# A change to a kernel

A Trainium2 kernel in Tile for eight cores. Each change is traced through the code before it is run; then its result is given, and at the end why.

## The inputs

From the reference program:

~~~python
kernel_name = 'mk_early_fusion_d1_tok_img1024_r4_fcc297'
~~~

The reference program's inputs, by name, type and shape, before any split over the cores:

~~~text
x: bfloat16 [32, 96, 96, 3]
txt: bfloat16 [32, 77, 256]
L0_tok_W: bfloat16 [256, 768]
L0_tok_b: bfloat16 [256]
L0_attn_Wq: bfloat16 [256, 256]
L0_attn_Wk: bfloat16 [256, 256]
L0_attn_Wv: bfloat16 [256, 256]
L0_attn_Wo: bfloat16 [256, 256]
L0_ffn_phi_w: bfloat16 [2048, 256]
L0_ffn_phi_b: bfloat16 [2048]
L0_ffn_expert_w: bfloat16 [64, 256, 256]
L0_ffn_expert_b: bfloat16 [64, 256]
~~~

## The kernel

This version passes the check below. Parts that the changes do not touch are left out, as marked.

~~~python
import numpy as np
import ml_dtypes
import concourse.bass as bass
import concourse.tile as tile
from concourse import mybir
BF = mybir.dt.bfloat16
F32 = mybir.dt.float32
ACTF = mybir.ActivationFunctionType
ALU = mybir.AluOpType
AX = mybir.AxisListType
GROUPS = [list(range(8))]
CORES = ("core_a", "core_b", "hbm")
NB = 4
T = 113
NP = 36
C = 256
NH = 16
DH = 16
# ... lines 19 to 24 stand in the diff
        "txt": (CORES, None, None),
        "L0_ffn_expert_w": (CORES, None, None),
        "L0_ffn_expert_b": (CORES, None),
    }
def _constants():
    bf = ml_dtypes.bfloat16
    ident = np.eye(128, dtype=np.float32)
    rot = np.zeros((128, 128), np.float32)
# ... lines 33 to 35 left out
    sel = (np.arange(128)[:, None] % 32 == np.arange(128)[None, :] % 32).astype(np.float32)
    inv = 1.0 / 10000.0 ** (np.arange(0, DH, 2, dtype=np.float32) / DH)
    freqs = np.arange(T, dtype=np.float32)[:, None] * inv[None, :]
    cos = np.repeat(np.cos(freqs), 2, axis=1).T
# ... lines 40 to 59 stand in the diff
    def run(self):
        ops, by = self.ops, self.by
        users = {o["name"]: [] for o in ops}
        for o in ops:
# ... lines 64 to 74 stand in the diff
                banks += g[1]
                gives.remove(g)
            picked = None
            nxt = []
# ... lines 79 to 95 stand in the diff
                t = min(n for n in nxt if n > t + 1e-9)
# ... lines 97 to 112 stand in the diff
    out = outs[0]
    x, txt = ins["x"], ins["txt"]
# ... lines 115 to 123 stand in the diff
        wk = es.enter_context(tc.sbuf_pool(name="wk", bufs=4))
        wb = es.enter_context(tc.sbuf_pool(name="wb", bufs=2))
        pb = es.enter_context(tc.psum_pool(name="pb", bufs=8))
        def gb():
            return pb.tile([128, 512], F32, name="ps", tag="b")
        def gp(shape, dt=F32):
            return pb.tile(shape, dt, name="ps", tag="b")
# ... lines 131 to 137 stand in the diff
        wraw = sb("wraw", [128, 4, 2, 256])
# ... lines 139 to 286 stand in the diff
        CT = sb("CT", [128, NB, 16, T])
        xsE = phr[:].rearrange("p t d -> p (t d)").rearrange("p (j u d) -> p j u d", j=8, u=2)
        xgE = ph2[:].rearrange("p t d -> p (t d)")[:, 0:4096].rearrange("p (j f) -> p j f", j=8)
        xs = [sb("xs%d" % u, [128, 8, 256]) for u in range(2)]
        xg = [sb("xg%d" % u, [128, 8, 256]) for u in range(2)]
        XT = sb("XT", [128, 2, 2, 128])
        xc = sb("xc", [128, 2, 256], F32)
        mv3 = sb("mv3", [128, 2, 2], F32)
        rs3 = sb("rs3", [128, 2], F32)
        xt = sb("xt", [128, 2, 256])
        ys = sb("ys", [128, 2, 256])
# ... lines 298 to 310 stand in the diff
                    for r in (r0, r0 + 1):
                        R["A", b, r] = gb()
                    for mp in range(4):
                        for r in (r0, r0 + 1):
                            nc.tensor.matmul(
                                R["A", b, r][0:T, mp * T:(mp + 1) * T],
                                qm[r * 32:(r + 1) * 32, mp // 2, mp % 2, b, :], kT[r * 32:(r + 1) * 32, mp // 2, b, :], start=True, stop=True)
                return fn
            def Am(r):
                def fn(e):
                    nc.vector.tensor_reduce(
# ... lines 322 to 330 stand in the diff
                for mp in range(4):
                    nc.tensor.transpose(pm[:, mp, 0:T], nmPs[b][:, mp].rearrange("p r c -> p (r c)"), ident[0:T, 0:T])
# ... lines 333 to 340 stand in the diff
                for r in range(4):
                    R["C", b, r] = gb()
                for r in range(4):
                    nc.tensor.matmul(R["C", b, r][0:T, 0:452], onesm[r * 32:(r + 1) * 32, 0:T], nmT[r * 32:(r + 1) * 32].rearrange("p m t -> p (m t)"), start=True, stop=False)
                for m in range(2):
                    for r in range(4):
                        nc.tensor.matmul(
                            R["C", b, r][0:T, m * 226:m * 226 + 226].rearrange("p (a t) -> p a t", a=2),
                            kT[r * 32:(r + 1) * 32, m, b, :], qm[r * 32:(r + 1) * 32, m, :, b, :], start=False, stop=(m == 1))
            def Cx(r):
# ... lines 351 to 359 stand in the diff
                for h in range(NH):
                    nc.tensor.matmul(po[:, h, :], R["pT", b][:, ((h % 8) // 2) * 4 + (h // 8) * 2 + h % 2, :], va[:, b, h, :], start=True, stop=True)
            def Dr(e):
                nc.vector.reciprocal(rsA[:, b, :], R["D", b][:, :, DH])
# ... lines 364 to 372 stand in the diff
                onf = R["on", b][:].rearrange("p h d -> p (h d)")
                for k in range(2):
                    nc.tensor.transpose(ps[:, k, 0:T], onf[:, k * 128:(k + 1) * 128], ident[0:T, 0:T])
# ... lines 376 to 383 stand in the diff
                for k in range(2):
                    nc.tensor.matmul(ps[:], R["oT", b][:, k, :], wT[:, k, 5, :], start=(k == 0), stop=(k == 1))
            def Fh(e):
                nc.vector.tensor_tensor(h2[:, b, :], R["F", b][:], hbf[:, b, :], ALU.add)
            def Fs(e):
                R["st", b] = wk.tile([T, 6], F32, name="st2")
                R["mv", b] = wk.tile([T, 2], F32, name="mv2")
                nc.vector.bn_stats(R["st", b][:], h2[:, b, :])
                nc.vector.bn_aggr(R["mv", b][:], R["st", b][:])
            def Fl(e):
                R["rs", b] = wk.tile([T, 1], F32, name="rs2")
                nc.scalar.activation(R["rs", b][:], R["mv", b][:, 1:2], ACTF.Ln, bias=epsc[0:T, :])
# ... lines 396 to 406 stand in the diff
                for k in range(2):
# ... lines 408 to 415 stand in the diff
                    R["H", b, u] = ps
                    for k in range(2):
                        nc.tensor.matmul(ps[0:T, :], x2T[:, k, b, :], phT[:, k, u * 512:(u + 1) * 512], start=(k == 0), stop=(k == 1))
                return fn
            def He(u):
                def fn(e):
                    if u == 0:
                        R["Ee", b] = wb.tile([T, 8, PS, 8], BF, name="E")
                    nc.scalar.activation(
                        R["Ee", b][:, u * 2:(u + 1) * 2].rearrange("p j s n -> p j n s"),
# ... lines 426 to 433 stand in the diff
                        R["t1", b] = wb.tile([T, 8, 16, 8], BF, name="t1")
                    E = R["Ee", b]
                    eng = nc.gpsimd if e == "POOL" else nc.vector
                    eng.tensor_tensor(R["t1", b][:, h * 4:h * 4 + 4], E[:, h * 4:h * 4 + 4, 0:16], E[:, h * 4:h * 4 + 4, 16:32], ALU.add)
                return fn
# ... lines 439 to 449 left out
                with nc.allow_low_precision("bf16 softmax weights"):
                    nc.vector.reciprocal(R["rb", b][:].rearrange("p j n -> p (j n)"), t4[:].rearrange("p j n -> p (j n)"))
            def ID(e):
# ... lines 453 to 462 stand in the diff
                    ps = gb()
                    R["J", b, g] = ps
                    for q in range(4):
                        t = g * 4 + q
                        for k in range(2):
                            nc.tensor.matmul(ps[:, q * T:(q + 1) * T], phT[:, k, t * 128:(t + 1) * 128], x2T[:, k, b, :], start=(k == 0), stop=(k == 1))
                return fn
            def Je(g):
                def fn(e):
                    nc.scalar.activation(CT[:, b, g * 4:g * 4 + 4, :].rearrange("p g t -> p (g t)"), R["J", b, g][:, 0:452], ACTF.Exp)
                return fn
# ... lines 474 to 478 left out
            def Jl(e):
                lnC = wk.tile([128, T], F32, name="lnC")
                nc.scalar.activation(lnC[:], R["pc", b][:], ACTF.Ln)
                R["rcb", b] = wk.tile([128, T], BF, name="rcb")
                nc.scalar.activation(R["rcb", b][:], lnC[:], ACTF.Exp, scale=-1.0)
# ... lines 484 to 494 stand in the diff
                R[key, u, j2] = ps
                for jj in range(2):
# ... lines 497 to 504 stand in the diff
            for j2 in range(4):
                xtilde("XE", (0, 1, 2), u, j2, xsE[:, j2 * 2:j2 * 2 + 2, u, :], 0.9)
        for b in range(NB):
            slots(b)
# ... lines 509 to 524 stand in the diff
                nc.tensor.matmul(R["px"][:], ident, xgE[:, r, :], start=(r == 0), stop=False)
        def RL(u):
            def fn(e):
# ... lines 528 to 536 stand in the diff
                st = wk.tile([128, 6], F32, name="st3")
                nc.vector.bn_stats(st[:], xc[:, u, :])
# ... lines 539 to 546 stand in the diff
            return fn
        def Ot(e):
            nc.scalar.activation(xt[:].rearrange("p u d -> p (u d)"), xc[:].rearrange("p u d -> p (u d)"), ACTF.Tanh)
        def Op(e):
            ps = gp([128, 2, 2, 128], BF)
            R["O"] = ps
# ... lines 553 to 566 stand in the diff
                R["P", a] = ps
                for k in range(3):
                    for nl in range(4):
# ... lines 570 to 573 left out
                            nc.tensor.matmul(o, lhs, ewt[:, n, k, :], start=(k == 0), stop=False, tile_position=(0, nl * 32))
                        else:
# ... lines 576 to 590 stand in the diff
                    R["M", b] = gp([T, 256])
                for j in range(8):
                    nc.tensor.matmul(R["M", b][:], CT[:, b, 2 * j + a, :], yg[:, a, j, :], start=(a == 0 and j == 0), stop=(a == 1 and j == 7))
# ... lines 594 to 602 stand in the diff
            incs = [cc.remote_dma_broadcast_einops(og[:, b], ob[:, b], remote_sem=cc.sems[b], repeat="R p f -> S p R f") for b in range(NB)]
            for b in range(NB):
                cc.wait_inc(cc.sems[b], incs[b], acquire=[og[:, b]])
        for b in range(NB):
            nc.sync.dma_start(out.rearrange("(r b) t c -> b t r c", b=NB)[b], og[:, b])
~~~

## The check

Each version is built for the chip and then run in the instruction-level simulator with its race detector on. The run must end, and the outputs must be finite and agree with the reference within bounds. A version can fail by a data race, a semaphore race, a deadlock, NaN or inf, wrong values, a read of memory that it has not written, or a refusal by the build. The simulator fills memory that was never written with NaN and refuses most reads of bytes that still belong to an earlier tile. Tile gives a tile its slot at its first write; tiles of one tag take their slots in the order in which the code first writes them, while other ready work may be reordered; a deadlock over slots is found when the kernel is built.

## Change 1, to the kernel above

~~~diff
--- before.py
+++ after.py
@@ -19,6 +19,7 @@
 NE = 64
 PS = 32
 NS = NE * PS
+SKEW = 3.0
 def input_shard_spec():
     return {
         "x": (CORES, None, None, None),
@@ -40,20 +41,21 @@
     sin = np.repeat(np.sin(freqs), 2, axis=1).T
     cos = np.tile(cos, (8, 1))
     sin = np.tile(sin, (8, 1))
-    mats = np.concatenate([ident, rot, sel, cos, sin], axis=1).astype(bf)
     mask = np.zeros((128, 2), np.float32)
     mask[:, 0] = (np.arange(128) // 16) % 2 == 0
     mask[:, 1] = (np.arange(128) // 16) % 2 == 1
-    return mats, mask
+    return np.concatenate([ident, rot, sel, cos, sin, mask], axis=1).astype(bf)
 class Plan:
     LAT = 0.2
-    def __init__(self, banks):
+    def __init__(self, banks, filler, fill_cost):
         self.ops = []
         self.by = {}
         self.banks = banks
-    def op(self, name, eng, cost, fn, deps=(), take=0, give=0, bias=0.0):
-        o = dict(name=name, eng=eng if isinstance(eng, tuple) else (eng,), cost=cost, fn=fn, deps=[d for d in deps if d],
-                 take=take, give=give, bias=bias, idx=len(self.ops))
+        self.filler = filler
+        self.fill_cost = fill_cost
+    def op(self, name, eng, fn, deps=(), take=0, give=0, bias=0.0):
+        o = dict(name=name, eng=eng, fn=fn, deps=[d for d in deps if d], take=take, give=give, bias=bias, idx=len(self.ops))
+        assert name not in self.by, name
         self.ops.append(o)
         self.by[name] = o
         return name
@@ -64,11 +66,13 @@
             for d in o["deps"]:
                 users[d].append(o)
         rank = {}
-        for o in reversed(ops):
-            rank[o["name"]] = o["cost"] + max([self.LAT + rank[u["name"]] for u in users[o["name"]]], default=0.0)
+        def ranked(o):
+            n = o["name"]
+            if n not in rank:
+                rank[n] = min(o["eng"].values()) + max([self.LAT + ranked(u) for u in users[n]], default=0.0)
+            return rank[n]
         free, done, banks, t = {}, {}, self.banks, 0.0
-        left = list(ops)
-        left.sort(key=lambda o: (-(rank[o["name"]] + o["bias"]), o["idx"]))
+        left = sorted(ops, key=lambda o: (-(ranked(o) + o["bias"]), o["idx"]))
         gives, order = [], []
         while left:
             for g in [g for g in gives if g[0] <= t + 1e-9]:
@@ -79,17 +83,19 @@
             for o in left:
                 if any(d not in done for d in o["deps"]):
                     continue
-                ready = max([done[d][0] + (0.0 if done[d][1] in o["eng"] else self.LAT) for d in o["deps"]], default=0.0)
-                engs = [e for e in o["eng"] if e == "NET" or free.get(e, 0.0) <= t + 1e-9]
-                if ready > t + 1e-9:
-                    nxt.append(ready)
+                best = None
+                for e, c in o["eng"].items():
+                    ready = max([done[d][0] + (0.06 if done[d][1] == e else self.LAT) for d in o["deps"]], default=0.0)
+                    if e != "NET":
+                        ready = max(ready, free.get(e, 0.0))
+                    if best is None or ready + c < best[0]:
+                        best = (ready + c, ready, e)
+                if best[1] > t + 1e-9:
+                    nxt.append(best[1])
                     continue
-                if not engs:
-                    nxt.append(min(free[e] for e in o["eng"]))
+                if o["take"] > banks + 1e-9:
                     continue
-                if o["take"] > banks:
-                    continue
-                picked = (o, engs[0])
+                picked = (o, best[2])
                 break
             if picked is None:
                 nxt += [g[0] for g in gives]
@@ -97,16 +103,23 @@
                 continue
             o, e = picked
             left.remove(o)
-            cost = o["cost"]
-            done[o["name"]] = (t + cost, e)
+            end = t + o["eng"][e]
+            done[o["name"]] = (end, e)
+            if e == "PE":
+                n = int((t - free.get(e, 0.0) - 0.1) / self.fill_cost)
+                order += [(None, e)] * max(n, 0)
             if e != "NET":
-                free[e] = t + cost
+                free[e] = end
             banks -= o["take"]
             if o["give"]:
-                gives.append((t + cost + self.LAT, o["give"]))
+                gives.append((end + self.LAT, o["give"]))
             order.append((o, e))
         for o, e in order:
-            o["fn"](e)
+            if o is None:
+                self.filler()
+            else:
+                o["fn"](e)
+        self.times = {k: v[0] for k, v in done.items()}
         return max(d[0] for d in done.values())
 def kernel(tc, ins, outs):
     nc = tc.nc
@@ -115,9 +128,7 @@
     tokw, tokb = ins["L0_tok_W"], ins["L0_tok_b"]
     phi_w, phi_b = ins["L0_ffn_phi_w"], ins["L0_ffn_phi_b"]
     ew, eb = ins["L0_ffn_expert_w"], ins["L0_ffn_expert_b"]
-    mats_np, mask_np = _constants()
-    mats_d = nc.inline_tensor(mats_np, name="mats")
-    mask_d = nc.inline_tensor(mask_np, name="maskt")
+    mats_d = nc.inline_tensor(_constants(), name="mats")
     import contextlib
     with contextlib.ExitStack() as es:
         wp = es.enter_context(tc.sbuf_pool(name="wts", bufs=1))
@@ -131,7 +142,7 @@
         nc.scalar.preload_act_table_set("natural_log_exp_and_others")
         def sb(name, shape, dt=BF):
             return wp.tile(shape, dt, name=name)
-        mats = sb("mats", [128, 3 * 128 + 2 * T])
+        mats = sb("mats", [128, 3 * 128 + 2 * T + 2])
         mask = sb("mask", [128, 2], F32)
         xr = sb("xr", [96, 2, 576])
         tw = sb("tw", [128, 2, 768])
@@ -139,148 +150,242 @@
         hbf = sb("hbf", [T, NB, C])
         tb = sb("tb", [1, C])
         phr = sb("phr", [128, 16, 256])
-        pbt = sb("pbt", [128, 16])
+        pbr = sb("pbr", [16, 128])
         ewt = sb("ewt", [128, 8, 2, 256])
         ebr = sb("ebr", [1, 8, 256])
-        nc.scalar.dma_start(mats[:], mats_d[:, :])
         nc.sync.dma_start(xr[:], x.rearrange("(t b) (n q l) w c -> (b n q) t (l w c)", t=2, n=6, q=8))
-        nc.scalar.dma_start(tw[:], tokw.rearrange("(o p) k -> p o k", p=128))
+        nc.sync.dma_start(mats[:], mats_d[:, :])
+        nc.sync.dma_start(tw[:], tokw.rearrange("(o p) k -> p o k", p=128))
         nc.gpsimd.dma_start(hbf[NP:T, :, :], txt.rearrange("b t c -> t b c"))
         nc.gpsimd.dma_start(tb[:], tokb.rearrange("(o c) -> o c", o=1))
         for i, nm in enumerate(["Wq", "Wk", "Wv", "Wo"]):
             nc.sync.dma_start(wraw[:, i], ins["L0_attn_" + nm].rearrange("(o p) k -> p o k", p=128))
         nc.sync.dma_start(phr[:], phi_w.rearrange("(t p) d -> p t d", p=128))
-        nc.gpsimd.dma_start(mask[:], mask_d[:, :])
-        with nc.allow_non_contiguous_dma(reason="small bias"):
-            nc.gpsimd.dma_start(pbt[:], phi_b.rearrange("(t p) -> p t", p=128))
+        nc.gpsimd.dma_start(pbr[:], phi_b.rearrange("(t p) -> t p", p=128))
         nc.sync.dma_start(ewt[:], ew.rearrange("n (k p) h -> p n k h", p=128))
         nc.gpsimd.dma_start(ebr[:], eb.rearrange("(o n) h -> o n h", o=1))
         ident = mats[:, 0:128]
         sel = mats[:, 256:384]
         cos = mats[:, 384:384 + T]
         sin = mats[:, 384 + T:384 + 2 * T]
+        zt = sb("zt", [128, 256])
+        nc.vector.memset(zt[:], 0.0)
         ones = sb("ones", [1, 128])
         nc.vector.memset(ones[:], 1.0)
         epsc = sb("epsc", [128, 1], F32)
         nc.vector.memset(epsc[:], 1e-5)
-        evac_i = [0]
-        def evac(o, i):
-            evac_i[0] += 1
-            if evac_i[0] % 2:
+        nhalf = sb("nhalf", [128, 1], F32)
+        nc.vector.memset(nhalf[:], -0.5)
+        xT = sb("xT", [96, 2, 8, 128])
+        nc.vector.memset(xT[:, :, :, 36:64], 0.0)
+        onesm = sb("onesm", [128, T])
+        nc.vector.memset(onesm[:], 1.0)
+        x2 = sb("x2", [T, NB, C + 1])
+        nc.vector.memset(x2[:, :, C:C + 1], 1.0)
+        va = sb("va", [T, NB, NH, DH + 1])
+        nc.gpsimd.memset(va[:, :, :, DH:DH + 1], 1.0)
+        nmPs = [sb("nmP%d" % i, [T, 4, 4, 32]) for i in range(4)]
+        for i in range(4):
+            nc.gpsimd.memset(nmPs[i][:], 0.0)
+        warm = gp([128, 256])
+        R = {}
+        P = Plan(7, lambda: nc.tensor.matmul(warm[:], zt[:, 0:128], zt[:], start=True, stop=True), 0.22)
+        nop = lambda e: None
+        def copier(e, o, i):
+            if e == "DVE":
                 nc.vector.tensor_copy(o, i)
             else:
                 nc.scalar.copy(o, i)
+        for nm, t in (("xr", 2.55), ("mats", 3.0), ("tw", 4.3), ("txt", 4.8), ("w0", 5.2), ("w1", 5.6), ("w2", 6.0), ("w3", 6.4), ("phr", 9.7), ("ew", 13.2)):
+            P.op(nm, {"NET": t}, nop)
         twT = sb("twT", [96, 8, 256])
+        xs2 = sb("xs2", [96, 2, 6, 96])
+        def f_tw(half):
+            def fn(e):
+                ps = gp([96, 4, 256], BF)
+                R["tw", half] = ps
+                for q in range(4):
+                    for o in range(2):
+                        k0 = (half * 4 + q) * 96
+                        nc.tensor.transpose(ps[:, q, o * 128:(o + 1) * 128], tw[:, o, k0:k0 + 96], ident)
+            return fn
+        def f_twe(half):
+            return lambda e: copier(e, twT[:, half * 4:half * 4 + 4, :], R["tw", half][:])
+        def f_xs(t):
+            return lambda e: nc.vector.tensor_copy(xs2[:, t].rearrange("p n (l k) -> p l n k", l=2), xr[:, t].rearrange("p (l n k) -> p l n k", l=2, n=6))
+        def f_xt(t):
+            def fn(e):
+                ps = gp([96, 6, 96], BF)
+                R["xt", t] = ps
+                for n2 in range(6):
+                    nc.tensor.transpose(ps[:, n2, :], xs2[:, t, n2], ident[0:96, 0:96])
+            return fn
+        def f_xte(t, b):
+            def fn(e):
+                dst = xT[:, t, :, b * 64:b * 64 + 36].rearrange("p q (n m) -> p n m q", m=6)
+                src = R["xt", t][:].rearrange("p m (b n q) -> p b n m q", b=2, n=6)[:, b]
+                copier(e, dst, src)
+            return fn
+        def f_emb(t):
+            def fn(e):
+                ps = gp([128, 256])
+                R["emb", t] = ps
+                nc.tensor.matmul(ps[0:100, :], ones[0:1, 0:100], tb[:], start=True, stop=False)
+                for q in range(8):
+                    nc.tensor.matmul(ps[0:100, :], xT[:, t, q, 0:100], twT[:, q, :], start=False, stop=(q == 7))
+            return fn
+        def f_embe(t, b):
+            return lambda e: copier(e, hbf[0:NP, 2 * t + b, :], R["emb", t][b * 64:b * 64 + 36, :])
+        for t in range(2):
+            P.op(("xs", t), {"DVE": 0.22}, f_xs(t), ["xr"])
+            P.op(("xt", t), {"PE": 0.3}, f_xt(t), [("xs", t), "mats"], take=1)
+            for b in range(2):
+                P.op(("xte", t, b), {"DVE": 0.37, "ACT": 0.3}, f_xte(t, b), [("xt", t)], give=0.5)
         for half in range(2):
-            ps = gp([96, 4, 256], BF)
-            for q in range(4):
-                for o in range(2):
-                    k0 = (half * 4 + q) * 96
-                    nc.tensor.transpose(ps[:, q, o * 128:(o + 1) * 128], tw[:, o, k0:k0 + 96], ident)
-            evac(twT[:, half * 4:half * 4 + 4, :], ps[:])
-        xs2 = sb("xs2", [96, 2, 6, 96])
+            P.op(("tw", half), {"PE": 0.47}, f_tw(half), ["tw", "mats"], take=1)
+            P.op(("twe", half), {"DVE": 0.6, "ACT": 0.9}, f_twe(half), [("tw", half)], give=1)
         for t in range(2):
-            nc.vector.tensor_copy(xs2[:, t].rearrange("p n (l k) -> p l n k", l=2), xr[:, t].rearrange("p (l n k) -> p l n k", l=2, n=6))
-        xT = sb("xT", [96, 2, 8, 128])
-        nc.gpsimd.memset(xT[:], 0.0)
-        for t in range(2):
-            ps = gp([96, 6, 96], BF)
-            for n2 in range(6):
-                nc.tensor.transpose(ps[:, n2, :], xs2[:, t, n2], ident[0:96, 0:96])
+            P.op(("emb", t), {"PE": 1.1}, f_emb(t), [("twe", 0), ("twe", 1), ("xte", t, 0), ("xte", t, 1), "txt"], take=1)
             for b in range(2):
-                dst = xT[:, t, :, b * 64:b * 64 + 36].rearrange("p q (n m) -> p n m q", m=6)
-                src = ps[:].rearrange("p m (b n q) -> p b n m q", b=2, n=6)[:, b]
-                evac(dst, src)
-        pe_ps = gp([128, 2, 256])
-        for t in range(2):
-            for q in range(8):
-                nc.tensor.matmul(pe_ps[0:100, t, :], xT[:, t, q, 0:100], twT[:, q, :], start=(q == 0), stop=False)
-            nc.tensor.matmul(pe_ps[0:100, t, :], ones[0:1, 0:100], tb[:], start=False, stop=True)
-        hv = hbf[0:NP].rearrange("p (t b) c -> p t b c", b=2)
-        evac(hv[:, :, 0, :], pe_ps[0:36])
-        evac(hv[:, :, 1, :], pe_ps[64:100])
+                P.op(("embe", t, b), {"DVE": 0.33, "ACT": 0.27}, f_embe(t, b), [("emb", t)], give=0.5)
         wT = sb("wT", [128, 2, 6, 256])
+        def f_wr(wi, ih):
+            def fn(e):
+                ps = gp([128, 2, 256])
+                R["wr", wi, ih] = ps
+                for oh in range(2):
+                    nc.tensor.matmul(ps[:, oh, :], wraw[:, wi, oh, ih * 128:(ih + 1) * 128], mats[:, 0:256], start=True, stop=True)
+            return fn
+        def f_wre(wi, ih):
+            return lambda e: copier(e, wT[:, ih, 2 * wi:2 * wi + 2, :].rearrange("p r (o c) -> p o r c", o=2), R["wr", wi, ih][:].rearrange("p o (r c) -> p o r c", r=2))
+        def f_wt(wi):
+            def fn(e):
+                ps = gp([128, 2, 256], BF)
+                R["wt", wi] = ps
+                for ih in range(2):
+                    for oh in range(2):
+                        nc.tensor.transpose(ps[:, ih, oh * 128:(oh + 1) * 128], wraw[:, wi, oh, ih * 128:(ih + 1) * 128], ident)
+            return fn
+        def f_wte(wi):
+            return lambda e: copier(e, wT[:, :, 2 + wi, :], R["wt", wi][:])
         for wi in range(2):
             for ih in range(2):
-                ps = gp([128, 2, 256])
-                for oh in range(2):
-                    nc.tensor.matmul(ps[:, oh, :], wraw[:, wi, oh, ih * 128:(ih + 1) * 128], mats[:, 0:256], start=True, stop=True)
-                evac(wT[:, ih, 2 * wi:2 * wi + 2, :].rearrange("p r (o c) -> p o r c", o=2), ps[:].rearrange("p o (r c) -> p o r c", r=2))
+                P.op(("wr", wi, ih), {"PE": 0.27}, f_wr(wi, ih), ["w%d" % wi], take=1)
+                P.op(("wre", wi, ih), {"DVE": 0.6, "ACT": 0.48}, f_wre(wi, ih), [("wr", wi, ih)], give=1)
         for wi in range(2, 4):
-            ps = gp([128, 2, 256], BF)
-            for ih in range(2):
-                for oh in range(2):
-                    nc.tensor.transpose(ps[:, ih, oh * 128:(oh + 1) * 128], wraw[:, wi, oh, ih * 128:(ih + 1) * 128], ident)
-            evac(wT[:, :, 2 + wi, :], ps[:])
-        def layernorm(src, dst, nm):
-            st = wk.tile([T, 6], F32, name="st" + nm)
-            mv = wk.tile([T, 2], F32, name="mv" + nm)
-            rs = wk.tile([T, 1], F32, name="rs" + nm)
-            nc.vector.bn_stats(st[:], src)
-            nc.vector.bn_aggr(mv[:], st[:])
-            nc.scalar.activation(rs[:], mv[:, 1:2], ACTF.Ln, bias=epsc[0:T, :])
-            nc.scalar.activation(rs[:], rs[:], ACTF.Exp, scale=-0.5)
-            nc.vector.tensor_scalar(dst, src, mv[:, 0:1], rs[:], ALU.subtract, ALU.mult)
+            P.op(("wt", wi), {"PE": 0.25}, f_wt(wi), ["w%d" % wi], take=1)
+            P.op(("wte", wi), {"DVE": 0.33, "ACT": 0.48}, f_wte(wi), [("wt", wi)], give=1)
         xln = sb("xln", [T, NB, C])
         xlT = sb("xlT", [128, 2, NB, T])
+        def norm1(b):
+            def s(e):
+                R["st1", b] = wk.tile([T, 6], F32, name="st1")
+                R["mv1", b] = wk.tile([T, 2], F32, name="mv1")
+                nc.vector.bn_stats(R["st1", b][:], hbf[:, b, :])
+                nc.vector.bn_aggr(R["mv1", b][:], R["st1", b][:])
+            def l(e):
+                R["rs1", b] = wk.tile([T, 1], F32, name="rs1")
+                nc.scalar.activation(R["rs1", b][:], R["mv1", b][:, 1:2], ACTF.Ln, bias=epsc[0:T, :])
+                nc.scalar.activation(R["rs1", b][:], R["rs1", b][:], ACTF.Exp, scale=-0.5)
+            def n(e):
+                nc.vector.tensor_scalar(xln[:, b, :], hbf[:, b, :], R["mv1", b][:, 0:1], R["rs1", b][:], ALU.subtract, ALU.mult)
+            def tp(e):
+                ps = gp([128, 2, T + 1], BF)
+                R["lt", b] = ps
+                for k in range(2):
+                    nc.tensor.transpose(ps[:, k, 0:T], xln[:, b, k * 128:(k + 1) * 128], ident[0:T, 0:T])
+            P.op(("ls", b), {"DVE": 0.54}, s, [("embe", b // 2, b % 2), "txt"])
+            P.op(("ll", b), {"ACT": 0.42}, l, [("ls", b)])
+            P.op(("ln", b), {"DVE": 0.26}, n, [("ll", b)])
+            P.op(("lt", b), {"PE": 0.13}, tp, [("ln", b)], take=1)
+            P.op(("lte", b), {"DVE": 0.27, "ACT": 0.24}, lambda e: copier(e, xlT[:, :, b, :], R["lt", b][:, :, 0:T]), [("lt", b)], give=1)
         for b in range(NB):
-            layernorm(hbf[:, b, :], xln[:, b, :], "1")
-            ps = gp([128, 2, T + 1], BF)
-            for k in range(2):
-                nc.tensor.transpose(ps[:, k, 0:T], xln[:, b, k * 128:(k + 1) * 128], ident[0:T, 0:T])
-            nc.scalar.copy(xlT[:, :, b, :], ps[:, :, 0:T])
+            norm1(b)
         qm = sb("qm", [128, 2, 2, NB, T])
         kT = sb("kT", [128, 2, NB, T])
         cosb = cos.unsqueeze(1).broadcast_to([128, NB, T])
         sinb = sin.unsqueeze(1).broadcast_to([128, NB, T])
+        P.op("mask", {"DVE": 0.1}, lambda e: nc.vector.tensor_copy(mask[:], mats[:, 384 + 2 * T:386 + 2 * T]), ["mats"])
+        def qk(m, wi):
+            def mm(rr):
+                def fn(e):
+                    pq = gb()
+                    R["qk", m, wi, rr] = pq
+                    for k in range(2):
+                        nc.tensor.matmul(pq[:, 0:452], wT[:, k, 2 * wi + rr, m * 128:(m + 1) * 128], xlT[:, k].rearrange("p b t -> p (b t)"), start=(k == 0), stop=(k == 1))
+                return fn
+            def rt(e):
+                R["rt", m, wi] = wk.tile([128, NB, T], BF, name="rt")
+                nc.scalar.copy(R["rt", m, wi][:].rearrange("p b t -> p (b t)"), R["qk", m, wi, 1][:, 0:452])
+            def ta(e):
+                R["ta", m, wi] = wk.tile([128, NB, T], BF, name="ta")
+                nc.vector.tensor_tensor(R["ta", m, wi][:], R["qk", m, wi, 0][:, 0:452].rearrange("p (b t) -> p b t", b=NB), cosb, ALU.mult)
+            def tb2(e):
+                R["tb2", m, wi] = wk.tile([128, NB, T], BF, name="tb2")
+                nc.vector.tensor_tensor(R["tb2", m, wi][:], R["rt", m, wi][:], sinb, ALU.mult)
+            def add(e):
+                if wi == 0:
+                    R["tq", m] = wb.tile([128, NB, T], BF, name="tq")
+                nc.vector.tensor_tensor(kT[:, m] if wi else R["tq", m][:], R["ta", m, wi][:], R["tb2", m, wi][:], ALU.add)
+            def msk(par):
+                def fn(e):
+                    if e == "ACT":
+                        nc.scalar.mul(qm[:, m, par], R["tq", m][:], mask[:, par:par + 1])
+                    else:
+                        nc.vector.tensor_scalar(qm[:, m, par], R["tq", m][:], mask[:, par:par + 1], None, ALU.mult)
+                return fn
+            for rr in range(2):
+                P.op(("qk", m, wi, rr), {"PE": 0.48}, mm(rr), [("wre", wi, 0), ("wre", wi, 1)] + [("lte", b) for b in range(NB)], take=1)
+            P.op(("rt", m, wi), {"ACT": 0.43}, rt, [("qk", m, wi, 1)], give=1)
+            P.op(("ta", m, wi), {"DVE": 0.54}, ta, [("qk", m, wi, 0)], give=1)
+            P.op(("tb2", m, wi), {"DVE": 0.3}, tb2, [("rt", m, wi)])
+            P.op(("add", m, wi), {"DVE": 0.3}, add, [("ta", m, wi), ("tb2", m, wi)])
+            if wi == 0:
+                for par in range(2):
+                    P.op(("qm", m, par), {"DVE": 0.25}, msk(par), [("add", m, wi), "mask"])
         for m in range(2):
             for wi in range(2):
-                pqs = []
-                for rr in range(2):
-                    pq = gb()
-                    pqs.append(pq)
-                    for k in range(2):
-                        nc.tensor.matmul(pq[:, 0:452], wT[:, k, 2 * wi + rr, m * 128:(m + 1) * 128], xlT[:, k].rearrange("p b t -> p (b t)"), start=(k == 0), stop=(k == 1))
-                ta = wb.tile([128, NB, T], BF, name="ta")
-                tb2 = wb.tile([128, NB, T], BF, name="tb2")
-                rt = wb.tile([128, NB, T], BF, name="rt")
-                nc.scalar.copy(rt[:].rearrange("p b t -> p (b t)"), pqs[1][:, 0:452])
-                nc.vector.tensor_tensor(ta[:], pqs[0][:, 0:452].rearrange("p (b t) -> p b t", b=NB), cosb, ALU.mult)
-                nc.vector.tensor_tensor(tb2[:], rt[:], sinb, ALU.mult)
-                if wi == 1:
-                    nc.vector.tensor_tensor(kT[:, m], ta[:], tb2[:], ALU.add)
-                else:
-                    tq = wb.tile([128, NB, T], BF, name="tq")
-                    nc.vector.tensor_tensor(tq[:], ta[:], tb2[:], ALU.add)
-                    for par in range(2):
-                        nc.vector.tensor_scalar(qm[:, m, par], tq[:], mask[:, par:par + 1], None, ALU.mult)
-        va = sb("va", [T, NB, NH, DH + 1])
-        nc.gpsimd.memset(va[:], 1.0)
+                qk(m, wi)
+        def vmm(b):
+            def fn(e):
+                ps = gp([T, 256])
+                R["v", b] = ps
+                for k in range(2):
+                    nc.tensor.matmul(ps[:], xlT[:, k, b, :], wT[:, k, 4, :], start=(k == 0), stop=(k == 1))
+            return fn
+        def vev(b):
+            return lambda e: copier(e, va[:, b, :, 0:DH], R["v", b][:].rearrange("p (h d) -> p h d", h=NH))
         for b in range(NB):
-            ps = gp([T, 256])
-            for k in range(2):
-                nc.tensor.matmul(ps[:], xlT[:, k, b, :], wT[:, k, 4, :], start=(k == 0), stop=(k == 1))
-            nc.scalar.copy(va[:, b, :, 0:DH], ps[:].rearrange("p (h d) -> p h d", h=NH))
+            P.op(("v", b), {"PE": 0.25}, vmm(b), [("lte", b), ("wte", 2)], take=1)
+            P.op(("ve", b), {"ACT": 0.27, "DVE": 0.34}, vev(b), [("v", b)], give=1)
         ph2 = sb("ph2", [128, 16, 257])
+        phT = sb("phT", [128, 2, NS])
+        def f_pbe(e):
+            nc.vector.tensor_copy(ph2[:, :, 256], R["pb"][:])
+        def f_pb(e):
+            R["pb"] = gp([128, 16], BF)
+            nc.tensor.transpose(R["pb"][:], pbr[:], ident[0:16, 0:16])
+        def f_ph(t):
+            sl = slice(t * 8, t * 8 + 8)
+            return lambda e: nc.gpsimd.tensor_tensor(ph2[:, sl, 0:256], phr[:, sl, :], phr[:, sl, 128:129].broadcast_to([128, 8, 256]), ALU.subtract)
+        P.op("pb", {"PE": 0.1}, f_pb, ["phr"], take=1)
+        P.op("pbe", {"DVE": 0.1}, f_pbe, ["pb"], give=1)
         for t in range(2):
-            sl = slice(t * 8, t * 8 + 8)
-            nc.gpsimd.tensor_tensor(ph2[:, sl, 0:256], phr[:, sl, :], phr[:, sl, 128:129].broadcast_to([128, 8, 256]), ALU.subtract)
-        nc.gpsimd.tensor_copy(ph2[:, :, 256], pbt[:])
-        phT = sb("phT", [128, 2, NS])
+            P.op(("ph", t), {"POOL": 3.6}, f_ph(t), ["phr"])
+        def f_pt(k, g):
+            def fn(e):
+                ps = gp([128, 1024], BF)
+                R["pt", k, g] = ps
+                for t in range(8):
+                    nc.tensor.transpose(ps[:, t * 128:(t + 1) * 128], ph2[:, g * 8 + t, k * 129:k * 129 + 128], ident)
+            return fn
+        def f_pte(k, g):
+            return lambda e: copier(e, phT[:, k, g * 1024:(g + 1) * 1024], R["pt", k, g][:])
         for k in range(2):
             for g in range(2):
-                ps = gp([128, 1024], BF)
-                for t in range(8):
-                    nc.tensor.transpose(ps[:, t * 128:(t + 1) * 128], ph2[:, g * 8 + t, k * 129:k * 129 + 128], ident)
-                evac(phT[:, k, g * 1024:(g + 1) * 1024], ps[:])
-        onesm = sb("onesm", [128, T])
-        nc.vector.memset(onesm[:], 1.0)
-        nmPs = [sb("nmP%d" % i, [T, 4, 4, 32]) for i in range(4)]
-        for i in range(4):
-            nc.gpsimd.memset(nmPs[i][:], 0.0)
+                P.op(("pt", k, g), {"PE": 0.5}, f_pt(k, g), [("ph", g), "pbe"], take=1)
+                P.op(("pte", k, g), {"DVE": 0.6, "ACT": 0.9}, f_pte(k, g), [("pt", k, g)], give=1)
         h2 = sb("h2", [T, NB, C], F32)
-        x2 = sb("x2", [T, NB, C + 1])
-        nc.gpsimd.memset(x2[:, :, C:C + 1], 1.0)
         x2T = sb("x2T", [128, 2, NB, T])
         D = sb("D", [T, NB, 8, PS, 8])
         rsA = sb("rsA", [T, NB, NH], F32)
@@ -298,13 +403,6 @@
         yg = sb("yg", [128, 2, 8, 256])
         ob = sb("ob", [T, NB, C])
         og = D[:].rearrange("p b j s n -> p (b j s n)").rearrange("p (b r c) -> p b r c", r=8, b=NB)
-        R = {}
-        P = Plan(8)
-        def copier(e, o, i):
-            if e == "DVE":
-                nc.vector.tensor_copy(o, i)
-            else:
-                nc.scalar.copy(o, i)
         def batch(b):
             def A(r0):
                 def fn(e):
@@ -322,9 +420,9 @@
                         nmPs[b][:, :, r, 0], R["A", b, r][0:T, 0:452].rearrange("p (m t) -> p m t", m=4), AX.X, ALU.max, negate=True)
                 return fn
             for r0 in (0, 2):
-                P.op(("A", b, r0), "PE", 0.45, A(r0), take=2)
+                P.op(("A", b, r0), {"PE": 0.25}, A(r0), [("add", m, 1) for m in range(2)] + [("qm", m, par) for m in range(2) for par in range(2)], take=2, bias=SKEW * (NB - b))
                 for r in (r0, r0 + 1):
-                    P.op(("Am", b, r), "DVE", 0.54, Am(r), [("A", b, r0)], give=1)
+                    P.op(("Am", b, r), {"DVE": 0.54}, Am(r), [("A", b, r0)], give=1, bias=SKEW * (NB - b))
             def Bp(e):
                 pm = gp([128, 4, T + 1], BF)
                 R["B", b] = pm
@@ -333,8 +431,8 @@
             def Bc(e):
                 R["nmT", b] = wk.tile([128, 4, T], BF, name="nmT")
                 nc.scalar.copy(R["nmT", b][:], R["B", b][:, :, 0:T])
-            P.op(("Bp", b), "PE", 0.35, Bp, [("Am", b, r) for r in range(4)], take=1)
-            P.op(("Bc", b), "ACT", 0.43, Bc, [("Bp", b)], give=1)
+            P.op(("Bp", b), {"PE": 0.35}, Bp, [("Am", b, r) for r in range(4)], take=1, bias=SKEW * (NB - b))
+            P.op(("Bc", b), {"ACT": 0.43}, Bc, [("Bp", b)], give=1, bias=SKEW * (NB - b))
             def Cp(e):
                 nmT = R["nmT", b]
                 R["pT", b] = wb.tile([T, NH, T], BF, name="pT")
@@ -351,9 +449,9 @@
                 def fn(e):
                     nc.scalar.activation(R["pT", b][:, r * 4:r * 4 + 4, :].rearrange("p h t -> p (h t)"), R["C", b, r][0:T, 0:452], ACTF.Exp, scale=0.25)
                 return fn
-            P.op(("C", b), "PE", 0.9, Cp, [("Bc", b)], take=4)
+            P.op(("C", b), {"PE": 0.9}, Cp, [("Bc", b)], take=4, bias=SKEW * (NB - b))
             for r in range(4):
-                P.op(("Cx", b, r), "ACT", 0.43, Cx(r), [("C", b), ("D", b - 2) if b >= 2 else None], give=1)
+                P.op(("Cx", b, r), {"ACT": 0.43}, Cx(r), [("C", b), ("D", b - 2) if b >= 2 else None], give=1, bias=SKEW * (NB - b))
             def Dp(e):
                 po = gp([T, NH, DH + 1])
                 R["D", b] = po
@@ -364,9 +462,9 @@
             def Do(e):
                 R["on", b] = wk.tile([T, NH, DH], BF, name="on")
                 nc.vector.tensor_tensor(R["on", b][:], R["D", b][:, :, 0:DH], rsA[:, b, :].unsqueeze(2).broadcast_to([T, NH, DH]), ALU.mult)
-            P.op(("D", b), "PE", 1.4, Dp, [("Cx", b, r) for r in range(4)], take=1)
-            P.op(("Dr", b), "DVE", 0.17, Dr, [("D", b)])
-            P.op(("Do", b), "DVE", 0.34, Do, [("Dr", b)], give=1)
+            P.op(("D", b), {"PE": 1.4}, Dp, [("Cx", b, r) for r in range(4)] + [("ve", b)], take=1, bias=SKEW * (NB - b))
+            P.op(("Dr", b), {"DVE": 0.17}, Dr, [("D", b)], bias=SKEW * (NB - b))
+            P.op(("Do", b), {"DVE": 0.34}, Do, [("Dr", b)], give=1, bias=SKEW * (NB - b))
             def Ep(e):
                 ps = gp([128, 2, T + 1], BF)
                 R["E", b] = ps
@@ -376,8 +474,8 @@
             def Ec(e):
                 R["oT", b] = wk.tile([128, 2, T], BF, name="oT")
                 nc.scalar.copy(R["oT", b][:], R["E", b][:, :, 0:T])
-            P.op(("Ep", b), "PE", 0.2, Ep, [("Do", b)], take=1)
-            P.op(("Ec", b), "ACT", 0.24, Ec, [("Ep", b)], give=1)
+            P.op(("Ep", b), {"PE": 0.2}, Ep, [("Do", b)], take=1, bias=SKEW * (NB - b))
+            P.op(("Ec", b), {"ACT": 0.24}, Ec, [("Ep", b)], give=1, bias=SKEW * (NB - b))
             def Fp(e):
                 ps = gp([T, 256])
                 R["F", b] = ps
@@ -396,11 +494,11 @@
                 nc.scalar.activation(R["rs", b][:], R["rs", b][:], ACTF.Exp, scale=-0.5)
             def Fx(e):
                 nc.vector.tensor_scalar(x2[:, b, 0:C], h2[:, b, :], R["mv", b][:, 0:1], R["rs", b][:], ALU.subtract, ALU.mult)
-            P.op(("Fp", b), "PE", 0.3, Fp, [("Ec", b)], take=1)
-            P.op(("Fh", b), "DVE", 0.34, Fh, [("Fp", b)], give=1)
-            P.op(("Fs", b), "DVE", 0.41, Fs, [("Fh", b)])
-            P.op(("Fl", b), "ACT", 0.42, Fl, [("Fs", b)])
-            P.op(("Fx", b), "DVE", 0.32, Fx, [("Fl", b)])
+            P.op(("Fp", b), {"PE": 0.3}, Fp, [("Ec", b), ("wte", 3)], take=1, bias=SKEW * (NB - b))
+            P.op(("Fh", b), {"DVE": 0.34}, Fh, [("Fp", b)], give=1, bias=SKEW * (NB - b))
+            P.op(("Fs", b), {"DVE": 0.41}, Fs, [("Fh", b)], bias=SKEW * (NB - b))
+            P.op(("Fl", b), {"ACT": 0.42}, Fl, [("Fs", b)], bias=SKEW * (NB - b))
+            P.op(("Fx", b), {"DVE": 0.32}, Fx, [("Fl", b)], bias=SKEW * (NB - b))
             def Gp(e):
                 ps = gp([128, 2, T + 1], BF)
                 R["G", b] = ps
@@ -408,8 +506,8 @@
                     nc.tensor.transpose(ps[:, k, 0:T], x2[:, b, k * 129:k * 129 + 128], ident[0:T, 0:T])
             def Gc(e):
                 nc.scalar.copy(x2T[:, :, b, :], R["G", b][:, :, 0:T])
-            P.op(("Gp", b), "PE", 0.2, Gp, [("Fx", b)], take=1)
-            P.op(("Gc", b), "ACT", 0.24, Gc, [("Gp", b)], give=1)
+            P.op(("Gp", b), {"PE": 0.2}, Gp, [("Fx", b)], take=1, bias=SKEW * (NB - b))
+            P.op(("Gc", b), {"ACT": 0.24}, Gc, [("Gp", b)], give=1, bias=SKEW * (NB - b))
             def H(u):
                 def fn(e):
                     ps = gb()
@@ -426,8 +524,8 @@
                         R["H", b, u][0:T].rearrange("p (j n s) -> p j n s", s=PS, j=2), ACTF.Exp)
                 return fn
             for u in range(4):
-                P.op(("H", b, u), "PE", 0.65, H(u), [("Gc", b)], take=1)
-                P.op(("He", b, u), "ACT", 0.48, He(u), [("H", b, u), ("He", b, u - 1) if u else None, ("ID", b - 2) if b >= 2 else None], give=1)
+                P.op(("H", b, u), {"PE": 0.65}, H(u), [("Gc", b), ("pte", 0, u // 2), ("pte", 1, u // 2)], take=1, bias=SKEW * (NB - b))
+                P.op(("He", b, u), {"ACT": 0.48}, He(u), [("H", b, u), ("He", b, u - 1) if u else None, ("ID", b - 2) if b >= 2 else None], give=1, bias=SKEW * (NB - b))
             def It1(h):
                 def fn(e):
                     if h == 0:
@@ -453,10 +551,10 @@
                 nc.vector.tensor_tensor(D[:, b], R["Ee", b][:], R["rb", b][:].unsqueeze(2).broadcast_to([T, 8, PS, 8]), ALU.mult)
             on_dve = b == NB - 1
             for h in range(2):
-                P.op(("It1", b, h), "DVE" if on_dve else "POOL", 0.33 if on_dve else 1.15, It1(h), [("He", b, 2 * h + 1), ("It1", b, 0) if h else None])
-            P.op(("It2", b), "DVE", 0.54, It2, [("It1", b, 0), ("It1", b, 1)])
-            P.op(("It4", b), "DVE", 0.82, It4, [("It2", b)])
-            P.op(("ID", b), "DVE", 1.14, ID, [("It4", b)])
+                P.op(("It1", b, h), {"DVE": 0.34} if on_dve else {"POOL": 1.15}, It1(h), [("He", b, 2 * h + 1), ("It1", b, 0) if h else None], bias=SKEW * (NB - b))
+            P.op(("It2", b), {"DVE": 0.54}, It2, [("It1", b, 0), ("It1", b, 1)], bias=SKEW * (NB - b))
+            P.op(("It4", b), {"DVE": 0.82}, It4, [("It2", b)], bias=SKEW * (NB - b))
+            P.op(("ID", b), {"DVE": 1.14}, ID, [("It4", b)], bias=SKEW * (NB - b))
         def slots(b):
             def J(g):
                 def fn(e):
@@ -484,11 +582,11 @@
             def Jm(e):
                 nc.vector.tensor_tensor(CT[:, b], CT[:, b], R["rcb", b][:].unsqueeze(1).broadcast_to([128, 16, T]), ALU.mult)
             for g in range(4):
-                P.op(("J", b, g), "PE", 0.6, J(g), [("Gc", b)], take=1)
-                P.op(("Je", b, g), "ACT", 0.43, Je(g), [("J", b, g)], give=1)
-            P.op(("Js", b), "PE", 1.2, Js, [("Je", b, g) for g in range(4)], take=1)
-            P.op(("Jl", b), "ACT", 0.4, Jl, [("Js", b)], give=1)
-            P.op(("Jm", b), "DVE", 1.0, Jm, [("Jl", b)])
+                P.op(("J", b, g), {"PE": 0.6}, J(g), [("Gc", b), ("pte", 0, g // 2), ("pte", 1, g // 2)], take=1)
+                P.op(("Je", b, g), {"ACT": 0.43}, Je(g), [("J", b, g)], give=1)
+            P.op(("Js", b), {"PE": 1.2}, Js, [("Je", b, g) for g in range(4)], take=1)
+            P.op(("Jl", b), {"ACT": 0.4}, Jl, [("Js", b)], give=1)
+            P.op(("Jm", b), {"DVE": 1.0}, Jm, [("Jl", b)])
         def xtilde(key, bs, u, j2, dst, cost):
             def mm(e):
                 ps = gp([128, 2, 256])
@@ -497,8 +595,8 @@
                     j = j2 * 2 + jj
                     for b in bs:
                         nc.tensor.matmul(ps[:, jj, :], D[:, b, j, u * 16:(u + 1) * 16].rearrange("p s n -> p (s n)"), x2[:, b, 0:C], start=(b == bs[0]), stop=(b == bs[-1]))
-            P.op((key, u, j2), "PE", cost, mm, [("ID", b) for b in bs], take=1)
-            P.op((key + "e", u, j2), ("ACT", "DVE"), 0.55, lambda e: copier(e, dst, R[key, u, j2][:]), [(key, u, j2)], give=1)
+            P.op((key, u, j2), {"PE": cost}, mm, [("ID", b) for b in bs], take=1)
+            P.op((key + "e", u, j2), {"ACT": 0.48, "DVE": 0.6}, lambda e: copier(e, dst, R[key, u, j2][:]), [(key, u, j2)], give=1)
         for b in range(NB):
             batch(b)
         for u in range(2):
@@ -509,16 +607,15 @@
         for u in range(2):
             for j2 in range(4):
                 xtilde("XL", (3,), u, j2, xs[u][:, j2 * 2:j2 * 2 + 2, :], 0.3)
-        def a2a(e):
-            with tc.collective(replica_groups=GROUPS, shared_outs=[xgE, xg[0][:], xg[1][:]], sems=3) as cc:
-                pieces = [(xgE, xsE.rearrange("p j u d -> p j (u d)")), (xg[0][:], xs[0][:]), (xg[1][:], xs[1][:])]
+        def exchange(pieces, stream):
+            with tc.collective(replica_groups=GROUPS, shared_outs=[o for o, i in pieces], sems=len(pieces), stream=stream) as cc:
                 incs = [cc.remote_dma_broadcast_einops(o, i, remote_sem=sem, rearrange="R p S f -> S p R f") for (o, i), sem in zip(pieces, cc.sems)]
                 for (o, i), sem, inc in zip(pieces, cc.sems, incs):
                     cc.wait_inc(sem, inc, acquire=[o])
-        nop = lambda e: None
-        P.op("netE", "NET", 5.0, nop, [("XEe", u, j) for u in range(2) for j in range(4)])
-        P.op("net0", "NET", 3.0, nop, [("XLe", 0, j) for j in range(4)] + ["netE"])
-        P.op("net1", "NET", 3.0, a2a, [("XLe", 1, j) for j in range(4)] + ["net0"])
+        P.op("netE", {"NET": 4.5}, lambda e: exchange([(xgE, xsE.rearrange("p j u d -> p j (u d)"))], None), [("XEe", u, j) for u in range(2) for j in range(4)])
+        P.op("netL", {"NET": 0.0}, lambda e: exchange([(xg[u][:], xs[u][:]) for u in range(2)], "late"), [("XLe", u, j) for u in range(2) for j in range(4)] + ["netE"])
+        P.op("net0", {"NET": 2.9}, nop, [("XLe", 0, j) for j in range(4)])
+        P.op("net1", {"NET": 2.9}, nop, [("XLe", 1, j) for j in range(4)])
         def RE(e):
             R["px"] = gb()
             for r in range(8):
@@ -528,9 +625,9 @@
                 for r in range(8):
                     nc.tensor.matmul(R["px"][:, u * 256:(u + 1) * 256], ident, xg[u][:, r, :], start=False, stop=(u == 1 and r == 7))
             return fn
-        P.op("RE", "PE", 2.1, RE, ["netE", "net1"], take=1)
-        P.op("RL0", "PE", 1.1, RL(0), ["RE", "net0"])
-        P.op("RL1", "PE", 1.1, RL(1), ["RL0", "net1"])
+        P.op("RE", {"PE": 2.1}, RE, ["netE"], take=1)
+        P.op("RL0", {"PE": 1.1}, RL(0), ["RE", "net0", "netL"])
+        P.op("RL1", {"PE": 1.1}, RL(1), ["RL0", "net1", "netL"])
         def Oc(u):
             def fn(e):
                 nc.vector.tensor_scalar(xc[:, u, :], R["px"][:, u * 256:(u + 1) * 256], -33000.0, 65000.0, ALU.max, ALU.min)
@@ -539,8 +636,8 @@
                 nc.vector.bn_aggr(mv3[:, u, :], st[:])
             return fn
         def Ol(e):
-            nc.scalar.activation(rs3[:], mv3[:, :, 1], ACTF.Ln, bias=epsc[:])
-            nc.scalar.activation(rs3[:], rs3[:], ACTF.Exp, scale=-0.5)
+            nc.gpsimd.tensor_tensor(rs3[:], mv3[:, :, 1], epsc[:].broadcast_to([128, 2]), ALU.add)
+            nc.gpsimd.tensor_tensor(rs3[:], rs3[:], nhalf[:].broadcast_to([128, 2]), ALU.pow)
         def On(u):
             def fn(e):
                 nc.vector.tensor_scalar(xc[:, u, :], xc[:, u, :], mv3[:, u, 0:1], rs3[:, u:u + 1], ALU.subtract, ALU.mult)
@@ -553,14 +650,15 @@
             for u in range(2):
                 for k in range(2):
                     nc.tensor.transpose(ps[:, k, u, :], xt[:, u, k * 128:(k + 1) * 128], ident)
-        P.op("Oc0", "DVE", 0.75, Oc(0), ["RL0", "RL1"])
-        P.op("Oc1", "DVE", 0.75, Oc(1), ["RL1"], give=1)
-        P.op("Ol", "ACT", 0.42, Ol, ["Oc0", "Oc1"])
-        P.op("On0", "DVE", 0.33, On(0), ["Ol"])
-        P.op("On1", "DVE", 0.33, On(1), ["Ol"])
-        P.op("Ot", "ACT", 1.8, Ot, ["On0", "On1"] + [("Jl", b) for b in range(NB)])
-        P.op("Op", "PE", 0.45, Op, ["Ot"], take=1)
-        P.op("Ox", "DVE", 0.34, lambda e: nc.vector.tensor_copy(XT[:], R["O"][:]), ["Op"], give=1)
+        P.op("Oc0", {"DVE": 0.75}, Oc(0), ["RL0", "RL1"])
+        P.op("Oc1", {"DVE": 0.75}, Oc(1), ["RL1"], give=1)
+        P.op("Ol", {"POOL": 0.75}, Ol, ["Oc0", "Oc1"])
+        P.op("On0", {"DVE": 0.33}, On(0), ["Ol"])
+        P.op("On1", {"DVE": 0.33}, On(1), ["Ol"])
+        P.op("tab", {"ACT": 1.3}, lambda e: nc.scalar.preload_act_table_set("exp_and_others"), [("Jl", b) for b in range(NB)])
+        P.op("Ot", {"ACT": 0.55}, Ot, ["On0", "On1", "tab"])
+        P.op("Op", {"PE": 0.45}, Op, ["Ot"], take=1)
+        P.op("Ox", {"DVE": 0.34}, lambda e: nc.vector.tensor_copy(XT[:], R["O"][:]), ["Op"], give=1)
         def Pe(a):
             def fn(e):
                 ps = gp([128, 256])
@@ -576,15 +674,16 @@
                             nc.tensor.matmul(o, ones[0:1, 0:32], ebr[:, n, :], start=False, stop=True, tile_position=(0, nl * 32))
             return fn
         for a in range(2):
-            P.op(("P", a), "PE", 0.8, Pe(a), ["Ox"], take=1)
-            P.op(("ys", a), "ACT" if a == 0 else "DVE", 0.35, (lambda a: lambda e: copier(e, ys[:, a, :], R["P", a][:]))(a), [("P", a)], give=1)
+            P.op(("P", a), {"PE": 0.8}, Pe(a), ["Ox"], take=1)
+            P.op(("ys", a), {"ACT": 0.27} if a == 0 else {"DVE": 0.34}, (lambda a: lambda e: copier(e, ys[:, a, :], R["P", a][:]))(a), [("P", a)], give=1)
         def gather(e):
             with tc.collective(replica_groups=GROUPS, shared_outs=[yg[:]], sems=2) as cc:
                 incs = [cc.remote_dma_broadcast_einops(yg[:, a], ys[:, a], remote_sem=cc.sems[a], repeat="R p f -> S p R f") for a in range(2)]
                 for a in range(2):
                     cc.wait_inc(cc.sems[a], incs[a], acquire=[yg[:, a]])
-        P.op(("ag", 0), "NET", 3.0, nop, [("ys", 0)])
-        P.op(("ag", 1), "NET", 3.0, gather, [("ys", 1), ("ag", 0)])
+        P.op("agE", {"NET": 0.0}, gather, [("ys", 0), ("ys", 1)])
+        P.op(("ag", 0), {"NET": 2.8}, nop, [("ys", 0)])
+        P.op(("ag", 1), {"NET": 2.8}, nop, [("ys", 1)])
         def M(a, b):
             def fn(e):
                 if a == 0:
@@ -594,9 +693,9 @@
             return fn
         for a in range(2):
             for b in range(NB):
-                P.op(("M", a, b), "PE", 1.0, M(a, b), [("ag", a), ("ag", 1), ("Jm", b), ("M", 0, b) if a else None], take=1 - a, bias=NB - b)
+                P.op(("M", a, b), {"PE": 1.0}, M(a, b), ["agE", ("ag", a), ("Jm", b), ("M", 0, b) if a else None], take=1 - a, bias=NB - b)
                 if a:
-                    P.op(("Mo", b), "DVE", 0.34, (lambda b: lambda e: nc.vector.tensor_tensor(ob[:, b, :], R["M", b][:], h2[:, b, :], ALU.add))(b), [("M", 1, b)], give=1)
+                    P.op(("Mo", b), {"DVE": 0.34}, (lambda b: lambda e: nc.vector.tensor_tensor(ob[:, b, :], R["M", b][:], h2[:, b, :], ALU.add))(b), [("M", 1, b)], give=1)
         with tc.manual_schedule(engines={mybir.EngineType.PE, mybir.EngineType.Activation, mybir.EngineType.DVE}):
             P.run()
         with tc.collective(replica_groups=GROUPS, shared_outs=[og], sems=NB) as cc:
~~~

### Trace

1. The hunks in order.
 - `SKEW` is a new constant.
 - `_constants` appends `mask` to `mats`.
 - `Plan` takes a cost per engine, a filler and 7 banks. It ranks recursively.
 - `run` emits filler matmuls on PE.
 - Loads: `mats` and `tw` move to the sync queue; `pbt` becomes `pbr` [16,128].
 - New tiles include `zt`, `nhalf` and `warm` (PSUM tag "b"). `xT`, `onesm`, `x2`, `va` and `nmPs` move earlier with smaller memsets.
 - The embedding, weight transposes, first layernorm, q/k/v and phi blocks become ops. `rt`, `ta` and `tb2` move to `wk`.
 - Deps and a bias are added in `batch`, and deps in `slots`.
 - `a2a` splits into `exchange` for `netE` and `exchange(..., "late")` for `netL`.
 - `Ol` moves to GpSimd with `pow`. `tab` loads an activation table before `Ot`. `agE` carries the gather.

2. `mats` width: 128·3 + 2·113 + 2 = 612 columns, equal to the tile's `3 * 128 + 2 * T + 2`. `mask` is copied from columns 610:612 (`384 + 2 * T:386 + 2 * T`). Both `qm` ops depend on "mask". The values 0 and 1 are exact in bf16.

3. Are all bytes of `xT` written? `f_emb` reads `xT[:, t, q, 0:100]`. `f_xte` with b=0 writes 0:36, the memset `xT[:, :, :, 36:64]` writes 36:64, and b=1 writes 64:100. Columns 100:128 are never read, so the smaller memset is enough.

4. `va`: the memset covers column DH only. `vev(b)` fills 0:DH, and `Dp` lists `("ve", b)`. `x2` column 256 is set to 1.0 by VectorE and `Fx` writes 0:C. `nmPs` is still zeroed whole. Each read is covered.

5. Phi bias: `pbr[t, p]` holds phi_b[t·128+p]. The transpose with `ident[0:16, 0:16]` gives [128,16], copied to `ph2[:, :, 256]`, which is the old `pbt[p, t]`. `f_pt` with k=1 reads columns 129..256 and depends on "pbe". Its sixteen bf16 outputs form whole aligned pairs, as the Trainium skill's PSUM page requires for 2-byte transposes.

6. `f_emb`: the bias matmul has start=True over 100 rows × 256 columns, and q=0..7 add, with stop at q=7. `embe` reads rows 0:36 and 64:100 into `hbf[0:NP, 2 * t + b]`; with x split `(t b)`, that is the batch index. `ls` depends on the matching `embe` and on "txt".

7. Can ACT and DVE collide on one bank? `xte` for b=0 and b=1 may run on different engines while reading one PSUM tile. The Trainium skill's PSUM page makes such a same-bank pair an error when unsynchronised. Tile, however, orders any two engines in one bank of a tensor, so the pair is serialised.

8. Does the filler upset slots? `warm` uses tag "b", with 8 buffers. It is first written by the first filler: about t=3.2, n = int((3.2−0.1)/0.22) = 14 copies. It then holds one slot until its last filler, and `Plan(7, ...)` leaves that bank out. Its repeated writes are all on PE, with start=True, over `zt`, which is memset first. Nothing reads `warm`, so its values cannot matter.

9. Slot deadlock: an op with `take` is emitted only after `gives` matured, and a give matures after its evacuating op was emitted. So the release precedes the claim in emission order. One weakness: `give=0.5` on two half-drained tiles sums to 1 with neither free. xt0 (about 3.2–3.5) and xt1 (3.5–3.8) are drained while two or three banks are in use. emb0 and emb1 are 1.1 apart on PE, their evacuations take about 0.3 each, and both have high rank. A full set of seven at that instant is not met.

10. Can the plan run out of banks? A takes 2+2, returned by four `Am`; C takes 4, returned by four `Cx`, whose extra dep D(b−2) needs one bank. px is held from RE to Oc1. The M tiles take 4 at the end and return by `Mo`. None needs an eighth bank.

11. SBUF pools: `rt`, `ta` and `tb2` are written four times each with `wk` bufs=4, so none is reused. `tq` has two instances in `wb` with bufs=2. `E`: He(b) depends on ID(b−2), so a slot frees first; `t1` follows through He. `pT` keeps its D(b−2) dep in `Cx`. A rough SBUF total is about 195 KiB of 208; the growth is about 5.4 KiB from those three tags plus under 2 KiB.

12. Names: keys such as `("tw", 0)` and "tw" differ, so the assert holds. Every dep (`("wte", 3)`, `("pte", 0, u // 2)`, "netL") is an op name before `run`. The closures bind their loop values through parameters. H(u) reads phT columns u·512, inside g=u//2; J(g) reads g·512, inside g//2.

13. Collectives: `netE` sends `xsE` (over `phr`) to `xgE` (over `ph2`). Local readers of both are tracked tiles, and `shared_outs` names the targets. `netL` is emitted after `netE` in every core, and `RL0` and `RL1` depend on it. RE reads only `xgE` after netE's wait. Are two streams safe together? Their targets, sources and semaphore lists are separate by the printed code; the builder's meaning of `stream` is not printed.

14. The gather: `agE` depends on both `ys`, and M depends on "agE" and `("ag", a)`, so it is emitted before every reader of `yg`.

15. `Ol` on GpSimd: `mv3`, `epsc`, `nhalf` and `rs3` are fp32 SBUF, so the PSUM ban does not apply. (var+1e-5)^−0.5 equals the old exp(−0.5·ln). The second op reads the partitions the same core wrote. The Trainium skill does not say whether GpSimd's tensor_tensor takes `pow`; a refusal there is the residual risk.

16. `tab` after all `Jl`: is any Ln or different set used later on ACT? He, Fl and Je all precede some Jl through Gc; `Ol` no longer uses Ln. Only Tanh and copies remain, and the Trainium skill's ScalarE page places tanh in `exp_and_others`.

17. Weighing: no step reached a failure. The riskiest new accesses are the late-stream exchange, closed by `["RE", "net0", "netL"]`, and the shared PSUM pool with `warm`, closed by `Plan(7, ...)`. What remains is `pow` on GpSimd and the unprinted stream behaviour. The forecast is a pass.

Verdict before the run: it passes the check (chance of passing: 77 in 100).

### Result

The version passed the check.

## Why change 1 passed

A near version deadlocked:

~~~text
concourse.bass_interp.DeadlockException: Deadlock detected!
Tile ta_420 (needed by I-421, InstTensorTensor from kernel.py::322) is waiting for a slot of tag 'ta' (without tag= or offset=, a tile's tag is its name) of pool 'wb' (bufs=2); all of that tag's slots are held by ta_388, ta_409.
If the tiles on a line above must be live at the same time, raise bufs= for their tag or give some of them another tag.
Core 0, ins I-432, InstTensorTensor from kernel.py::325 deadlocked waiting for instruction I-421, InstTensorTensor from kernel.py::322 to start in instruction I-432
[cut]
~~~

From that version to this one:

~~~diff
--- before.py
+++ after.py
@@ -316,11 +316,11 @@
                 return fn
             def rt(e):
-                R["rt", m, wi] = wb.tile([128, NB, T], BF, name="rt")
+                R["rt", m, wi] = wk.tile([128, NB, T], BF, name="rt")
                 nc.scalar.copy(R["rt", m, wi][:].rearrange("p b t -> p (b t)"), R["qk", m, wi, 1][:, 0:452])
             def ta(e):
-                R["ta", m, wi] = wb.tile([128, NB, T], BF, name="ta")
+                R["ta", m, wi] = wk.tile([128, NB, T], BF, name="ta")
                 nc.vector.tensor_tensor(R["ta", m, wi][:], R["qk", m, wi, 0][:, 0:452].rearrange("p (b t) -> p b t", b=NB), cosb, ALU.mult)
             def tb2(e):
-                R["tb2", m, wi] = wb.tile([128, NB, T], BF, name="tb2")
+                R["tb2", m, wi] = wk.tile([128, NB, T], BF, name="tb2")
                 nc.vector.tensor_tensor(R["tb2", m, wi][:], R["rt", m, wi][:], sinb, ALU.mult)
             def add(e):
~~~

The easiest place to break was slot order in the hand-scheduled query and key rotation. `with tc.manual_schedule(engines=...)` keeps the emission order of `P.run()` on PE, ACT and DVE, and the planner counts PSUM banks through `take` and `give` but counts no SBUF slots. Each of `rt`, `ta` and `tb2` is allocated four times, once per pair (m, wi), and nothing in the deps makes a later `ta` follow an earlier `add`: `ta` depends only on `("qk", m, wi, 0)`.

The near version held these tags in `wb`, with `bufs=2`. Its message says `ta_420` waits for a slot of tag `ta` of pool `wb`, all held by `ta_388` and `ta_409`, while I-432 waits for I-421 to start. Both are InstTensorTensor instructions. Counted from the head of the diff, line 322 is the multiply that writes `ta` and line 325 the one that writes `tb2`. So a further `ta` stood on DVE ahead of a `tb2` multiply, and DVE keeps that order; the `add` that would release a `ta` comes only after its own `tb2`.

With `wk` at `bufs=4`, four tiles per tag meet four slots, so no `ta`, `tb2` or `rt` ever waits for a slot. The rule comes from the message: a tag needs as many slots as tiles live together. In the kernel before the change, `ta` also sat in `wb`, but each iteration wrote its add straight after its `ta` and `tb2`, outside the manual schedule.

On a chip. No chip run of this version is shown, and a pass in the simulator leaves that open.

The trace in hindsight. The forecast was right. Step 11 decided it: "written four times each with `wk` bufs=4, so none is reused" is the protecting count, though it did not say that DVE's fixed order makes it necessary. The run settles two doubts, both for build and simulator only: `pow` on GpSimd (step 15) and the "late" stream (step 13). Step 9's bank timings and step 11's SBUF total rested on rough estimates, not a full count.

Step 9's "So the release precedes the claim in emission order" is false as a general closure: `give=0.5` lets two half-drained banks count as one, as the step itself then says.

Step 16 is false in "He, Fl and Je all precede some Jl through Gc" as far as He goes. `He` and `Jl` both follow `Gc`, but no dep puts `He` before a `Jl`, so an `He` may come after `tab`. It does no harm, because `He` uses Exp, the anchor of the set that `tab` loads. Step 1's "with smaller memsets" holds for `xT` and `va` only; those of `onesm`, `x2` and `nmPs` keep their size.

To carry over. When ops move into a hand-ordered schedule that counts only PSUM banks, count for each SBUF tag how many tiles can be written before the first is released, and compare that with `bufs` of its pool.
